# A change to a kernel

A Trainium2 kernel in raw Bass for eight cores. Each change is traced through the code before it is run; then its result is given, and at the end why.

## The inputs

From the reference program:

~~~python
kernel_name = 'mk_sandwich_d1_jaxref_1024_98165c'
def setup_inputs(seed: int = 0):
    np.random.seed(seed)
    _w = jnp.asarray
    def _L0_attn_setup():
        import jax, jax.numpy as jnp
        import numpy as np
        DIM = 1024
        STATE_DIM = 256
        SEL_HIDDEN = 512
        BATCH = 4
        SEQ = 4096
        key = jax.random.key(seed)
        ks = jax.random.split(key, 6)
        x = jax.random.normal(ks[0], (BATCH, SEQ, DIM), dtype=jnp.float32)
        W_in = jax.random.normal(ks[1], (STATE_DIM, DIM), dtype=jnp.float32) / np.sqrt(DIM)
        W_sel_in = jax.random.normal(ks[2], (SEL_HIDDEN, DIM), dtype=jnp.float32) / np.sqrt(DIM)
        W_sel_out = jax.random.normal(ks[3], (4 * STATE_DIM, SEL_HIDDEN), dtype=jnp.float32) / np.sqrt(SEL_HIDDEN)
        W_out = jax.random.normal(ks[4], (DIM, STATE_DIM), dtype=jnp.float32) / np.sqrt(STATE_DIM)
        d_param = jnp.ones((STATE_DIM,), dtype=jnp.float32)
        return {'x': x, 'W_in': W_in, 'W_sel_in': W_sel_in, 'W_sel_out': W_sel_out, 'W_out': W_out, 'd_param': d_param}
    _L0_attn_in = _L0_attn_setup()
    def _L0_ffn_setup():
        import jax, jax.numpy as jnp
        import numpy as np
        B, S, D_MODEL, D_HIDDEN = (4, 2048, 1024, 4096)
        def act_quant(x):
            scale = 127.0 / jnp.clip(jnp.max(jnp.abs(x), axis=-1, keepdims=True), 1e-05)
            return jnp.clip(jnp.round(x * scale), -128, 127) / scale
        def weight_quant(w):
            scale = 1.0 / jnp.clip(jnp.mean(jnp.abs(w)), 1e-05)
            return jnp.clip(jnp.round(w * scale), -1, 1) / scale
        def bit_linear(x, w):
            xq = x + jax.lax.stop_gradient(act_quant(x) - x)
            wq = w + jax.lax.stop_gradient(weight_quant(w) - w)
            return jnp.einsum('bsd,hd->bsh', xq, wq)
        def depthwise_conv1d(x_bcl, w, b):
            y = jax.lax.conv_general_dilated(x_bcl, w, window_strides=(1,), padding=[(1, 1)], dimension_numbers=('NCH', 'OIH', 'NCH'), feature_group_count=x_bcl.shape[1])
            return y + b[None, :, None]
        key = jax.random.key(seed)
        ks = jax.random.split(key, 5)
        lim1 = 1.0 / np.sqrt(D_MODEL)
        lim2 = 1.0 / np.sqrt(D_HIDDEN)
        limc = 1.0 / np.sqrt(3.0)
        return {'x': jax.random.normal(ks[0], (B, S, D_MODEL), dtype=jnp.float32), 'w1': jax.random.uniform(ks[1], (D_HIDDEN, D_MODEL), jnp.float32, -lim1, lim1), 'conv_w': jax.random.uniform(ks[2], (D_HIDDEN, 1, 3), jnp.float32, -limc, limc), 'conv_b': jax.random.uniform(ks[3], (D_HIDDEN,), jnp.float32, -limc, limc), 'w2': jax.random.uniform(ks[4], (D_MODEL, D_HIDDEN), jnp.float32, -lim2, lim2)}
    _L0_ffn_in = _L0_ffn_setup()
    _d = {
        "L0_attn_x": _L0_attn_in["x"],
        "L0_attn_W_in": _L0_attn_in["W_in"],
        "L0_attn_W_sel_in": _L0_attn_in["W_sel_in"],
        "L0_attn_W_sel_out": _L0_attn_in["W_sel_out"],
        "L0_attn_W_out": _L0_attn_in["W_out"],
        "L0_attn_d_param": _L0_attn_in["d_param"],
        "L0_ffn_w1": _L0_ffn_in["w1"],
        "L0_ffn_conv_w": _L0_ffn_in["conv_w"],
        "L0_ffn_conv_b": _L0_ffn_in["conv_b"],
        "L0_ffn_w2": _L0_ffn_in["w2"],
    }
    _x0 = _d["L0_attn_x"]
    _d["L0_attn_x"] = jax.random.normal(jax.random.fold_in(jax.random.key(seed), 1), (8, 4096, 1024), dtype=_x0.dtype)
    del _x0
    return _d
~~~

## The kernel

This version passes the check below. Parts that the changes do not touch are left out, as marked.

~~~python
import numpy as np
import concourse.bass as bass
import concourse.mybir as mybir
from contextlib import ExitStack
from concourse.bass_utils import run_bass_kernel_spmd
from concourse.alu_op_type import AluOpType as OP
# ... lines 7 to 12 stand in the diff
T_TOK = 4096
HD = 4096
NST = 256
SEL = 512
EPS = 1e-5
RC = 12582912.0
NG = 32
NB = 16
NF = 8
# ... lines 22 to 24 left out
NW = 32 * NF
NHALF = NG + 7
NSLOT = NW + 32 + LAG + 8
SEMS = (
    ["cst", "idb", "dp2", "wa0", "wa1", "wa2", "wa3", "wa4", "sm0", "sm1", "sm2", "womr", "wom", "wout"]
    + ["xl%d" % k for k in range(NXS)] + ["xo%d" % k for k in range(NXS)]
    + ["wp%d" % k for k in range(8)] + ["wc%d" % k for k in range(4)]
    + ["asum", "grd", "sgn", "wsr", "wmm", "wm1", "wmr", "cw", "mmm", "mS"]
# ... lines 33 to 43 stand in the diff
            + [t for p in range(29) for t in ((1, p), (2, p + 3))]
            + [(1, p) for p in range(29, 32)] + [(3, p) for p in range(32)])
ORDER = weight_order()
# ... lines 47 to 53 left out
def weight_steps():
    at, k = {}, 0
    for H in range(NHALF):
        for pos in "abcd":
            if (H < NG + 3 if pos in "ab" else H < 8 if pos == "c" else H < 8 or H % 2 and H < NG):
# ... lines 59 to 63 left out
def build_program():
    nc = bass.Bass("TRN2", target_bir_lowering=False)
    x_h = nc.dram_tensor("x", [T_TOK, D], F32, kind="ExternalInput").ap()
# ... lines 67 to 75 left out
    out_h = nc.dram_tensor("out", [T_TOK, D], F32, kind="ExternalOutput").ap()
    x2_h = nc.dram_tensor("x2c", [T_TOK, D], F32, kind="Internal").ap()
# ... lines 78 to 80 left out
    def sb(name, cols, dt):
        at = place[0]
        place[0] = at + (cols * size[dt] + 31) // 32 * 32
        return nc.alloc_sbuf_tensor_at(name, [128, cols], dt, offset=at)
# ... lines 85 to 88 left out
    identb = sb("identb", 128, BF16)
    ones = sb("ones", 128, F32)
    dp2 = sb("dp2", 2, F32)
# ... lines 92 to 97 stand in the diff
    meanS = sb("meanS", NG + 1, F32)
    sm = sb("sm", 256, F32)
# ... lines 100 to 130 left out
    h4 = sb("h4", NH4 * 512, BF16)
    xqT = [xqT0, sb("xqT1", 4096, BF16)]
# ... lines 133 to 140 stand in the diff
    kqB = sb("kqB", D, F32)
    xqmB = sb("xqmB", D, BF16)
# ... lines 143 to 148 stand in the diff
    assert max(a_end, b_end) <= nc.sbuf_usable_end, (a_end, b_end, nc.sbuf_usable_end)
    col = {}
    def sc(name, k=0, n=1):
        if (name, k) not in col:
            col[(name, k)] = sum(c for _, c in col.values()), n
            assert col[(name, k)][0] + n <= 256
        c, n = col[(name, k)]
        return sm[:, c:c + n]
    ps = lambda name, cols: st_.enter_context(nc.psum_tensor(name, [128, cols], F32))
    with st_:
        S = {s: st_.enter_context(nc.semaphore(s)) for s in SEMS}
        pF = ps("pF", 2048)
        pO = ps("pO", 1024)
        pT0 = ps("pT0", 512)
        pT1 = ps("pT1", 512)
        pT0b = pT0.ap().bitcast(BF16).rearrange("p (k t) -> p k t", k=8)
        pT1b = pT1.ap().bitcast(BF16).rearrange("p (k t) -> p k t", k=8)
# ... lines 166 to 170 left out
        nhalf = consts[:, 1:2]
# ... lines 172 to 174 left out
        bankW1 = [pO[:, 0:512], pO[:, 512:1024]]
        pairW2 = [pF[:, 0:1024], pF[:, 1024:2048]]
# ... lines 177 to 184 left out
        def pair(n):
            return h4[:, 512 * ring(n - 1):512 * ring(n - 1) + 1024]
# ... lines 187 to 206 left out
        def sync_program(e):
# ... lines 208 to 219 left out
            def issue(a, b):
                for k in range(a, min(b, len(ORDER))):
# ... lines 222 to 225 left out
                    if k == 99:
                        e.wait_ge(S["xq"], 4)
# ... lines 228 to 240 left out
            for H in range(NHALF):
                s = half(H)
                load_x(H + 2)
                if s["gx"] is not None:
                    g = s["gx"]
                    e.wait_ge(S["x2"], g + 1)
                    e.dma_start(out=x2_h[128 * g:128 * (g + 1), :], in_=slot(g)[:, 0:D]).then_inc(
# ... lines 248 to 251 left out
            for nm, v in ATT_END + ATT_DMA:
                e.wait_ge(S[nm], v)
            def load_x2q(g):
                if g >= NG:
                    return
                if g >= 6:
# ... lines 258 to 265 stand in the diff
                    e.wait_ge(S["fo"], G - 1)
                elif G == 0:
                    e.wait_ge(S["x2z"], 1)
                e.dma_start(out=x2r[G % 2][p0:p1, 0:D], in_=x2_h[r0:r0 + p1 - p0, :]).then_inc(
# ... lines 270 to 275 stand in the diff
            load_x2q(4)
            load_x2q(5)
            for n in range(NSLOT):
                m = n - 32 - LAG
# ... lines 280 to 298 stand in the diff
            for n in range(2):
                e.wait_ge(S["wa%d" % (3 + n)], 16)
                e.reduce_sum(sc("wom", n), wo_f[n][:, :], AX).then_inc(S["womr"], 1)
                e.wait_ge(S["womr"], n + 1)
                e.tensor_scalar(sc("wom", n), sc("wom", n), -1.0 / D, None, OP.mult).then_inc(S["wom"], 1)
            def mean_end(k):
                e.wait_ge(S["wmm"], k + 1)
                e.tensor_scalar(wcons[:, 2 * k:2 * k + 1], pT0[:, 0:1], 1.0 / (D * HD), 1e-5,
                                OP.mult, OP.max).then_inc(S["wm1"], 1)
                e.wait_ge(S["wm1"], k + 1)
                e.reciprocal(wcons[:, 2 * k + 1:2 * k + 2], wcons[:, 2 * k:2 * k + 1]).then_inc(S["wmr"], 1)
                if k == 0:
                    e.wait_ge(S["sm1"], 16)
                    e.tensor_scalar(cwt[:, :], cwt[:, :], wcons[:, 0:1], None, OP.mult).then_inc(S["cw"], 1)
            def ln3_max(g, src):
                e.tensor_reduce(sc("mx", g % 2), src[:, 0:D], AX, OP.max,
                                apply_absolute_value=True).then_inc(S["mx"], 1)
            def ln3_fin(g):
                k = g % 2
                mx, r3, mab, inv, a1, g1 = [sc(n, k) for n in ("mx", "r3", "mab", "inv", "a1", "g1")]
                e.wait_ge(S["mx"], g + 1)
                e.tensor_scalar(mab, mx, r3, 1e-5, OP.mult, OP.max)._wait_ge(S["r3"], g + 1).then_inc(S["mab"], 1)
                e.reciprocal(inv, mab)._wait_ge(S["mab"], g + 1).then_inc(S["inv"], 1)
# ... lines 322 to 329 stand in the diff
                s = half(H)
                for k in range(2):
# ... lines 332 to 336 left out
                if H < NG:
                    X, raw = slot(H), sc("bn1", H % 2, 12)
                    if H >= 2:
                        e.wait_ge(S["st1"], H - 1)
                    e.bn_stats(raw[:, 0:6], X[:, 0:512])._wait_ge(S["xl%d" % (H % NXS)], 16 * (H // NXS + 1))
                    e.bn_stats(raw[:, 6:12], X[:, 512:1024]).then_inc(S["st1a"], 1)
                    e.bn_aggr(X[:, D:D + 2], raw)._wait_ge(S["st1a"], H + 1).then_inc(S["st1"], 1)
                if s["go"] is not None:
                    g = s["go"]
                    raw, mv = sc("bn2", 0, 12), sc("m2", g % 2, 2)
                    if g:
                        e.wait_ge(S["st2"], g)
                    e.bn_stats(raw[:, 0:6], pO[:, 0:512])._wait_ge(S["po"], g + 1)
                    e.bn_stats(raw[:, 6:12], pO[:, 512:1024]).then_inc(S["st2a"], 1)
                    e.bn_aggr(mv, raw)._wait_ge(S["st2a"], g + 1).then_inc(S["st2"], 1)
                if s["gT"] is not None:
                    g = s["gT"]
                    b, i = g // 2, g % 2
                    dst = xinT[b % 2].ap().rearrange("p (k t) -> p k t", k=8)[:, :, 128 * i:128 * (i + 1)]
                    if b >= 2 and i == 0:
                        e.wait_ge(S["psel"], b - 1)
                    e.tensor_copy(dst, pT0b[:, :, :])._wait_ge(S["T1"], g + 1).then_inc(S["t1"], 1)
                if s["gk"] is not None:
                    quant_x(s["gk"], kqA, xqmA)
                for pos in "ab":
# ... lines 362 to 368 left out
                if s["br"] is not None:
# ... lines 370 to 374 left out
                    e.tensor_tensor(bu[:, :], bcg[:, 0:512], u[:, :], OP.mult)._wait_ge(
                        S["au"], b + 1).then_inc(S["vbu"], 1)
                    e.scalar_tensor_tensor(ad[:, 512:1024], ad[:, 512:1024], 1.0, u[:, :], OP.add,
                                           OP.mult).then_inc(S["vdu"], 1)
                    e.wait_ge(S["va"], b + 1)
                    for n in range(2):
                        init = 0.0 if b == 0 else ho[:, 256 * n + 255:256 * n + 256]
                        e.tensor_tensor_scan(h[:, 256 * n:256 * (n + 1)], ad[:, 256 * n:256 * (n + 1)],
                                             bu[:, 256 * n:256 * (n + 1)], init, OP.mult, OP.add)._wait_ge(
                            S["vbu"], b + 1).then_inc(S["vh"], 1)
                    e.tensor_tensor(ch[:, :], bcg[:, 512:1024], h[:, :], OP.mult)._wait_ge(
# ... lines 386 to 391 left out
                    e.scalar_tensor_tensor(y[:, 0:256], ad[:, 512:768], dp2[:, 0:1], ch[:, 0:256], OP.mult, OP.add)
                    e.scalar_tensor_tensor(y[:, 256:512], ad[:, 768:1024], dp2[:, 1:2], ch[:, 256:512],
                                           OP.mult, OP.add).then_inc(S["vy"], 1)
                if s["go"] is not None:
                    g = s["go"]
                    X = slot(g)
                    e.wait_ge(S["xn"], g + 1)
                    e.scalar_tensor_tensor(X[:, 0:D], pO[:, :], sc("r2", g % 2), X[:, 0:D], OP.mult,
                                           OP.add)._wait_ge(S["r2"], g + 1).then_inc(S["x2"], 1)
# ... lines 401 to 406 left out
                if H == NG + 2:
                    e.tensor_scalar(meanS[:, :], pT1[:, 0:NG + 1], -1.0, None, OP.mult)._wait_ge(
                        S["mmm"], 1).then_inc(S["mS"], 1)
            for nm, v in ATT_END + ATT_DMA:
                e.wait_ge(S[nm], v)
            def cols4(name, f):
                return sc(name, f % 2, 4)
# ... lines 414 to 420 stand in the diff
                                OP.mult).then_inc(S["qm"], 1)
            def quant_rnd(m):
                e.tensor_scalar(piece(m), piece(m), RC, -RC, OP.add, OP.add)._wait_ge(
                    S["qm"], m + 1).then_inc(S["q"], 1)
            def conv0(n):
                c, o = n % 32, n - NH4
                if n % 4 == 0:
                    e.wait_ge(S["re"], n // 4 + 1)
                if o >= 0:
                    e.wait_ge(S["w2"], 32 * (o // 32) + 24 + (o % 32) // 4 + 1)
                e.tensor_scalar(h43[:, ring(n), :], hp3[:, n % 8, 0:512], cwt[:, 3 * c:3 * c + 1],
                                cbt[:, c:c + 1], OP.mult, OP.add)._wait_ge(S["ev"], n + 1).then_inc(S["c0"], 1)
            def conv2(n):
                c = n % 32
                e.scalar_tensor_tensor(h43[:, ring(n), :], hp3[:, n % 8, 2:514], cwt[:, 3 * c + 2:3 * c + 3],
                                       h43[:, ring(n), :], OP.mult, OP.add)._wait_ge(
                    S["c0"], n + 1).then_inc(S["c2"], 1)
            def conv1(n):
# ... lines 439 to 462 stand in the diff
                e.tensor_scalar(mab, mab, 1e-5, None, OP.max)._wait_ge(S["sc1"], f + 1).then_inc(S["sc2"], 1)
# ... lines 464 to 477 stand in the diff
            for n in range(NSLOT):
                m = n - 32 - LAG
                f1, s1 = n // 32, n % 32
                if s1 == 4 and 1 <= f1 <= NF:
                    f = f1 - 1
                    if f >= 2:
                        e.wait_ge(S["q"], 32 * (f - 1))
                    e.tensor_copy(bc2[f % 2][:, :], pT1[:, :])._wait_ge(S["bcm"], f + 1).then_inc(S["bc2"], 1)
                g, r = 4 + n // 8, n % 8
                if g < NG:
                    if r == 1:
                        e.wait_ge(S["xq%d" % (g % 2)], 16 * ((g - 4) // 2 + 1))
                        ln3_max(g, x2q[g % 2])
                    if r == 3:
                        ln3_fin(g)
                    if r == 4:
                        quant_x(g, kqB, xqmB)
                cv = n - 1 if 0 <= n - 1 < NW else None
                mq = m + 1 if 0 <= m + 1 < NW else None
                mx = n - 3 if n % 2 == 0 and 0 <= n - 3 < NW else None
                if mq is not None:
                    quant_mul(mq)
# ... lines 500 to 512 stand in the diff
                    absmax_comb(f1 - 1)
                if s1 == 3 and 1 <= f1 <= NF:
                    scales(f1 - 1)
                if n == 31:
                    e.wait_ge(S["sgn"], 64)
# ... lines 518 to 524 stand in the diff
                    e.tensor_tensor(X0, hs4[:, (NF - 1) % 2, :, 0], cw3[:, :, 0], OP.mult).then_inc(S["lv"], 1)
                    e.tensor_tensor(X1, hs4[:, (NF - 1) % 2, :, 1], cw3[:, :, 1], OP.mult).then_inc(S["lv"], 1)
                    e.tensor_tensor(X0, X0, cbt[:, :], OP.add)._wait_ge(S["lv"], 1).then_inc(S["lv"], 1)
                    e.tensor_tensor(X0, X0, X1, OP.add)._wait_ge(S["lv"], 3).then_inc(S["lv"], 1)
                    e.wait_ge(S["la"], 1)
                    e.tensor_reduce(sc("mxx"), X0, AX, OP.max, apply_absolute_value=True).then_inc(S["lv"], 1)
                    m1, i1, s1_, g1 = [sc(c)[0:1, :] for c in ("mabx", "invx", "scx", "g2x")]
                    e.tensor_reduce(m1, pT0[0:1, 0:128], AX, OP.max)._wait_ge(S["lp"], 1).then_inc(S["lv"], 1)
                    e.tensor_scalar(m1, m1, 1e-5, None, OP.max)._wait_ge(S["lv"], 6).then_inc(S["lv"], 1)
                    e.reciprocal(i1, m1)._wait_ge(S["lv"], 7).then_inc(S["lv"], 1)
                    e.tensor_scalar(g1, m1, wcons[0:1, 2:3], 1.0 / 127.0, OP.mult, OP.mult).then_inc(S["lg"], 1)
                    e.tensor_scalar(s1_, i1, 127.0, None, OP.mult)._wait_ge(S["lv"], 8).then_inc(S["lv"], 1)
# ... lines 537 to 549 stand in the diff
                e.activation(dst, kwb(j)[:, :], AF.Sign, bias=nrc, saturate=False)._wait_ge(
                    S["grd"], j + 1).then_inc(S["sgn"], 1)
            n_sq = [0]
# ... lines 553 to 569 left out
            def ln3_sq(g, src, jk):
# ... lines 571 to 574 left out
                e.activation(jk[:, :], src[:, 0:D], AF.Square, accum_out=sc("ssq", g % 2)).then_inc(S["sq"], 1)
            def quant_k(g, src, kq):
                if g:
                    e.wait_ge(S["xq"], g)
                e.activation(kq[:, :], src[:, 0:D], AF.Identity, bias=rcc, scale=sc("a1", g % 2))._wait_ge(
                    S["a1"], g + 1).then_inc(S["k"], 1)
            def quant_Tev(g, dst, bank):
                e.activation(dst.rearrange("p (k t) -> p k t", k=8), bank[:, :, :], AF.Identity)._wait_ge(
                    S["T2"], g + 1).then_inc(S["t2"], 1)
            for H in range(NHALF):
# ... lines 585 to 588 left out
                if s["gq"] is not None:
                    quant_Tev(s["gq"], xqT0[:, D * s["gq"]:D * (s["gq"] + 1)], pT0b)
# ... lines 591 to 605 left out
                if H < NG:
# ... lines 607 to 609 left out
                    e.activation(xn[H % 2][:, :], slot(H)[:, 0:D], AF.Identity, scale=sc("r1", H % 2))._wait_ge(
# ... lines 611 to 619 left out
                if s["bg"] is not None:
# ... lines 621 to 623 left out
                    e.activation(ad[:, :], pF[:, 1024:2048], AF.Tanh, scale=0.5)._wait_ge(
# ... lines 625 to 627 left out
            for nm, v in ATT_END + ATT_DMA:
                e.wait_ge(S[nm], v)
            def tap1(n):
                c = n % 32
                if n >= 3:
                    e.wait_ge(S["cv"], n - 2)
                if n % 4 == 0:
                    e.wait_ge(S["re"], n // 4 + 1)
                e.activation(bt[n % 3][:, :], hp3[:, n % 8, 1:513], AF.Identity,
                             scale=cwt[:, 3 * c + 1:3 * c + 2])._wait_ge(S["ev"], n + 1).then_inc(S["bt"], 1)
            def silu(n):
                e.activation(pair(n), pair(n), AF.Silu)._wait_ge(S["cv"], n + 1).then_inc(S["si"], 1)
            def evac(n):
                if n >= 8:
                    e.wait_ge(S["c2"], n - 7)
                    e.wait_ge(S["bt"], n - 7)
                    if n % 4 == 0:
# ... lines 645 to 656 stand in the diff
                    tap1(n - 1)
                if n % 2 == 1 and 0 <= n - 2 < NW:
                    silu(n - 2)
                if n < NW:
                    evac(n)
                g, r = 4 + n // 8, n % 8
                if g < NG:
                    if r == 1:
                        e.wait_ge(S["xq%d" % (g % 2)], 16 * ((g - 4) // 2 + 1))
# ... lines 666 to 681 stand in the diff
                e.wait_ge(S["wsr"], i + 1)
                e.matmul(pT0[:, 0:1], ones[:, :], wsum[:, 64 * i + 32:64 * i + 33], start=True,
                         stop=True).then_inc(S["wmm"], 1)
            def quant_T(g, xqm, bank):
                e.wait_ge(S["xq"], g + 1)
                for c in range(8):
                    t = e.transpose(bank[:, c, :], xqm[:, 128 * c:128 * (c + 1)], identb[:, :])
                t.then_inc(S["T2"], 1)
            for H in range(NHALF):
                s = half(H)
                if s["go"] is not None:
# ... lines 693 to 699 left out
                    for n in range(2):
                        for jj in range(2):
                            t = e.matmul(pO[:, 512 * jj:512 * (jj + 1)],
                                         y[:, 256 * n + 128 * i:256 * n + 128 * (i + 1)],
                                         woutT[:, 1024 * n + 512 * jj:1024 * n + 512 * (jj + 1)],
                                         start=(n == 0), stop=(n == 1))
                    t.then_inc(S["po"], 1)
                if s["gT"] is not None:
# ... lines 708 to 711 left out
                    if 10 <= H <= 13:
                        e.wait_ge(S["t2"], H - 9)
# ... lines 714 to 722 left out
                for pos in "ab":
                    k = WSTEP.get((H, pos))
                    if k is not None and ORDER[k] in ((0, 31), (2, 31)):
                        e.wait_ge(S["t1"], H if H <= NG else NG)
                        if 9 <= H <= 12:
                            e.wait_ge(S["t2"], H - 8)
                        mean_mm(ORDER[k][0] // 2)
                    if pos == "a" and s["bu"] is not None:
# ... lines 731 to 736 left out
                        for n in range(2):
                            for k in range(8):
                                t = e.matmul(pT1[:, 256 * n:256 * (n + 1)],
# ... lines 740 to 751 left out
                    if pos == "a" and s["bg"] is not None:
# ... lines 753 to 755 left out
                        for at, order, nm in ((0, (2, 3, 4, 5), "pbc"), (1024, (0, 1, 6, 7), "pad")):
                            if at and b:
                                e.wait_ge(S["aad"], b)
                            for gi, m in enumerate(order):
# ... lines 760 to 763 left out
                            t.then_inc(S[nm], 1)
                for pos in "cd":
                    k = WSTEP.get((H, pos))
                    if k is not None and ORDER[k] in ((0, 31), (2, 31)):
# ... lines 768 to 774 stand in the diff
                    e.matmul(pT1[:, 0:NG + 1], wrap[:, :], nmean[:, 0:NG + 1], start=False, stop=True).then_inc(
                        S["mmm"], 1)
            for nm, v in ATT_END + ATT_DMA:
                e.wait_ge(S[nm], v)
            def w1_mm(n):
# ... lines 780 to 786 stand in the diff
                    t = e.matmul(bankW1[n % 2], w1q[:, HD * k + 128 * c:HD * k + 128 * (c + 1)], xT[:, :, k, :],
                                 start=(k == 0), stop=(k == 7))
                t.then_inc(S["w1"], 1)
            def w2_mm(m):
                f, g, j = m // 32, (m % 32) // 8, m % 8
                G = m // 8
                pb = pairW2[G % 2]
# ... lines 794 to 796 left out
                if G >= 2 and j == 0:
                    e.wait_ge(S["fa"], G - 1)
                for c in range(4 * j, 4 * j + 4):
                    for jj in range(2):
                        t = e.matmul(pb[:, 512 * jj:512 * (jj + 1)], h43[:, ring(32 * f + c), 128 * g:128 * (g + 1)],
                                     w2q[:, D * c + 512 * jj:D * c + 512 * (jj + 1)],
                                     start=(c == 0), stop=(c == 31))
                t.then_inc(S["w2"], 1)
            for n in range(NSLOT):
                m = n - 32 - LAG
                f1, s1 = n // 32, n % 32
                if n < NW:
                    w1_mm(n)
                if s1 == 3 and 1 <= f1 <= NF:
                    f = f1 - 1
                    e.wait_ge(S["am"], f + 1)
                    if f:
                        e.wait_ge(S["sc1"], f)
                    for g in range(4):
                        t = e.transpose(pT0b[:, g, :], amax[:, 128 * g:128 * (g + 1)], identb[:, :])
                    t.then_inc(S["amT"], 1)
                if s1 == 4 and 1 <= f1 <= NF:
# ... lines 819 to 848 stand in the diff
                    e.matmul(pT0[0:1, 0:128], sc("mxx"), identf[:, :], start=True, stop=True).then_inc(S["lp"], 1)
                    e.wait_ge(S["lv"], 9)
                    e.wait_ge(S["bc2"], NF - 1)
                    e.matmul(pT1[:, 0:1], ones[0:1, :], sc("scx")[0:1, :], start=True, stop=True).then_inc(S["lp"], 1)
        def gpsimd_program(e):
            e.memset(consts[:, 0:1], RC).then_inc(S["cst"], 1)
            e.memset(consts[:, 1:2], -0.5).then_inc(S["cst"], 1)
            e.memset(consts[:, 3:4], -RC).then_inc(S["cst"], 1)
# ... lines 857 to 863 stand in the diff
            e.dma_start(out=winT[:, :], in_=winT_h[:, :]).then_inc(S["wa0"], 16)
            e.dma_start(out=wselT[:, :], in_=wselT_h[:, :]).then_inc(S["wa1"], 16)
            e.dma_start(out=wsoT[:, :], in_=wsoT_h[:, :]).then_inc(S["wa2"], 16)
            def weight(k):
# ... lines 868 to 882 left out
                scale = wcons[:, 1:2] if h == 1 else wcons[:, 3:4]
                e.tensor_scalar(kwb(j)[:, :], stage(k)[:, :], scale, rcc, OP.mult, OP.add).then_inc(S["grd"], 1)
            def ln3_chain(g):
                k = g % 2
                e.tensor_scalar(sc("e3", k), sc("ssq", k), 1.0 / D, EPS, OP.mult, OP.add)._wait_ge(
                    S["sq"], g + 1).then_inc(S["e3"], 1)
                e.tensor_tensor(sc("r3", k), sc("e3", k), nhalf, OP.pow)._wait_ge(S["e3"], g + 1).then_inc(S["r3"], 1)
            for H in range(NHALF):
                s = half(H)
                if H < NG:
                    X, k, nm = slot(H), H % 2, nmean[:, H + 1:H + 2]
                    e.tensor_scalar(sc("e1", k), X[:, D + 1:D + 2], EPS, None, OP.add)._wait_ge(
                        S["st1"], H + 1).then_inc(S["e1"], 1)
                    e.tensor_scalar(nm, X[:, D:D + 1], -1.0, None, OP.mult).then_inc(S["nm"], 1)
                    e.tensor_tensor(sc("r1", k), sc("e1", k), nhalf, OP.pow)._wait_ge(
                        S["e1"], H + 1).then_inc(S["r1"], 1)
                if s["go"] is not None:
                    g = s["go"]
                    k = g % 2
                    e.tensor_scalar(sc("e2", k), sc("m2", k, 2)[:, 1:2], EPS, None, OP.add)._wait_ge(
                        S["st2"], g + 1).then_inc(S["e2"], 1)
                    e.tensor_tensor(sc("r2", k), sc("e2", k), nhalf, OP.pow)._wait_ge(
                        S["e2"], g + 1).then_inc(S["r2"], 1)
                if H < NG:
                    e.tensor_scalar(X[:, 0:D], X[:, 0:D], nm, one1, OP.add, OP.mult)._wait_ge(
                        S["nm"], H + 1).then_inc(S["cen"], 1)
# ... lines 909 to 913 left out
                    if (H, pos) in WSTEP:
                        weight(WSTEP[(H, pos)])
# ... lines 916 to 942 stand in the diff
                if n < NW and n % 4 == 0:
                    s = n // 4
                    f, c, b = s // 8, 4 * (s % 8), 4 * (s % 2)
                    if s >= 2:
                        e.wait_ge(S["c2"], 4 * s - 4)
                        e.wait_ge(S["bt"], 4 * s - 4)
                    if f:
                        e.wait_ge(S["sv"], s - 7)
                    else:
                        e.wait_ge(S["hsz"], 1)
                    e.tensor_copy(hp3[:, b:b + 4, 0:2], hs4[:, (f + 1) % 2, c:c + 4, :]).then_inc(S["re"], 1)
# ... lines 954 to 957 left out
                if n < NW and n % 4 == 3:
                    s = n // 4
                    f, c, b = s // 8, 4 * (s % 8), 4 * (s % 2)
                    if f:
                        e.wait_ge(S["re"], s - 7)
# ... lines 963 to 973 stand in the diff
                sync_program(e)
            @block.vector
# ... lines 976 to 987 left out
def _host_layout(inputs):
# ... lines 989 to 997 left out
    w1 = np.asarray(inputs["L0_ffn_w1"], f32)
    w2 = np.asarray(inputs["L0_ffn_w2"], f32)
# ... lines 1000 to 1002 left out
    return {
# ... lines 1004 to 1007 left out
        "w1T": fm(np.ascontiguousarray(w1.T), 8),
        "w2T": fm(np.ascontiguousarray(w2.T), 32),
# ... lines 1010 to 1024 left out
~~~

## The check

Each version is built for the chip and then run in the instruction-level simulator with its race detector on. The run must end, and the outputs must be finite and agree with the reference within bounds. A version can fail by a data race, a semaphore race, a deadlock, NaN or inf, wrong values, a read of memory that it has not written, or a refusal by the build. The simulator fills memory that was never written with NaN and refuses most reads of bytes that still belong to an earlier tile.

## Change 1, to the kernel above

~~~diff
--- before.py
+++ after.py
@@ -7,6 +7,7 @@
 F32 = mybir.dt.float32
 BF16 = mybir.dt.bfloat16
 F8 = mybir.dt.float8e4
+U16 = mybir.dt.uint16
 AF = mybir.ActivationFunctionType
 AX = mybir.AxisListType.X
 D = 1024
@@ -33,11 +34,11 @@
     + ["st1a", "st1", "e1", "nm", "r1", "cen", "xn", "T1", "t1", "pu", "psel", "au", "selh", "pbc", "pad",
        "abc", "aad", "va", "vbu", "vdu", "vh", "vch", "vy", "po", "st2a", "st2", "e2", "r2", "x2"]
     + ["mx", "sq", "e3", "r3", "mab", "inv", "a1", "k", "xq", "T2", "t2"]
-    + ["hsz", "xq0", "xq1", "x2z", "x2l0", "x2l1", "ot0", "ot1"]
-    + ["w1", "ev", "re", "sv", "bt", "c0", "c2", "cv", "si", "mmP", "mmN", "amc", "am", "amT", "sc1", "sc2",
+    + ["tq%d" % k for k in range(4)] + ["hsz", "xq0", "xq1", "x2z", "x2lx", "x2l0", "x2l1", "ot0", "ot1"]
+    + ["w1", "ev", "re", "sv", "bt", "c0", "c2", "cv", "si", "ab", "mm", "am", "amT", "sc1", "sc2",
        "sc3", "g2", "s2", "bcm", "bc2", "qm", "q", "w2", "fsa", "fs", "fc1", "fc2", "fc3", "fc4", "fc5", "fc",
        "fa", "fo"]
-    + ["lv", "la", "lp", "lg"]
+    + ["lv", "la", "lp", "lg", "lw", "lc", "ls", "lf", "lx", "lo", "fh"]
 )
 def weight_order():
     return ([(0, p) for p in range(32)] + [(2, p) for p in range(3)]
@@ -92,6 +93,7 @@
     cwt = sb("cwt", 96, F32)
     cbt = sb("cbt", 32, F32)
     wcons = sb("wcons", 4, F32)
+    sel4 = sb("sel4", 1, F32)
     consts = sb("consts", 8, F32)
     wsum = sb("wsum", 128, F32)
     nmean = sb("nmean", NG + 2, F32)
@@ -133,8 +135,8 @@
     hp = sb("hp", 8 * 514, BF16)
     hs = sb("hs", 2 * 32 * 2, BF16)
     bt = [sb("bt%d" % k, 512, BF16) for k in range(3)]
-    accP = sb("accP", 1024, BF16)
-    accN = sb("accN", 1024, BF16)
+    acc = sb("acc", 1024, BF16)
+    mag = sb("mag", 1024, BF16)
     amax = sb("amax", 512, BF16)
     bc2 = [sb("bc2_%d" % k, 512, BF16) for k in range(2)]
     x2q = [sb("x2q%d" % k, D, F32) for k in range(2)]
@@ -143,6 +145,8 @@
     junkB = sb("junkB", D, BF16)
     hx = sb("hx", 64, F32)
     hxq = sb("hxq", 32, BF16)
+    yl = kqB
+    yx, x2x = x2q
     yev = [sb("yev%d" % k, D, F32) for k in range(2)]
     x2r = [sb("x2r%d" % k, D, F32) for k in range(2)]
     b_end = place[0]
@@ -258,8 +262,15 @@
                     e.wait_ge(S["k"], g - 1)
                 e.dma_start(out=x2q[g % 2][:, :], in_=x2_h[128 * g:128 * (g + 1), :]).then_inc(
                     S["xq%d" % (g % 2)], 16)
+            def group_T(g):
+                e.wait_ge(S["xq"], g + 1)
+                if g >= 8:
+                    e.wait_ge(S["w1"], 32 * (g // 4 - 1))
+                dst = xqT[g // 4 % 2][:, D * (g % 4):D * (g % 4 + 1)]
+                e.dma_start_transpose(out=dst.rearrange("p (k t) -> p k t", k=8), in_=xqmB[:, :]).then_inc(
+                    S["tq%d" % (g % 4)], 16)
             def load_x2(G):
-                if G > NG:
+                if G >= NG:
                     return
                 p0, p1, r0 = rows(G)
                 if G >= 2:
@@ -270,6 +281,12 @@
                     S["x2l%d" % (G % 2)], 16)
             def store(G):
                 p0, p1, r0 = rows(G)
+                if G == NG - 1:
+                    for i in range(2):
+                        e.wait_ge(S["fh"], i + 1)
+                        e.dma_start(out=out_h[r0:r0 + 128, 512 * i:512 * (i + 1)],
+                                    in_=yev[G % 2][:, 512 * i:512 * (i + 1)]).then_inc(S["ot%d" % i], 16)
+                    return
                 e.wait_ge(S["fo"], G + 1)
                 e.dma_start(out=out_h[r0:r0 + p1 - p0, :], in_=yev[G % 2][p0:p1, :]).then_inc(
                     S["ot%d" % (G % 2)], 16)
@@ -280,19 +297,26 @@
                 g, r = 4 + n // 8, n % 8
                 if g < NG and r == 3:
                     load_x2q(g + 2)
+                if g < NG and r == 5:
+                    group_T(g)
                 if WATT + n < len(ORDER):
                     weight(WATT + n)
+                if n == NW + 2:
+                    e.wait_ge(S["k"], NG)
+                    e.dma_start(out=x2x[0:1, 0:D], in_=x2_h[T_TOK - 1:T_TOK, :]).then_inc(S["x2lx"], 16)
+                if n == NW + 31:
+                    e.wait_ge(S["lo"], 1)
+                    e.dma_start(out=out_h[T_TOK - 1:T_TOK, :], in_=yx[0:1, 0:D]).then_inc(S["ot0"], 16)
                 if n == 32:
                     load_x2(0)
                     load_x2(1)
                 if m >= 11 and m % 8 == 3 and (m - 11) // 8 < NG:
                     store((m - 11) // 8)
                     load_x2((m - 11) // 8 + 2)
-            store(NG)
-            e.wait_ge(S["ot0"], 16 * 17)
+            e.wait_ge(S["ot0"], 16 * 18)
             e.wait_ge(S["ot1"], 16 * 16)
         def vector_program(e):
-            e.wait_ge(S["cst"], 9)
+            e.wait_ge(S["cst"], 14)
             e.tensor_copy(identb[:, :], identf[:, :]).then_inc(S["idb"], 1)
             e.wait_ge(S["sm0"], 16)
             e.tensor_scalar_mul(dp2[:, :], dp2[:, :], 0.5).then_inc(S["dp2"], 1)
@@ -322,8 +346,10 @@
                 e.tensor_scalar(g1, mab, 1.0 / 127.0, None, OP.mult)
                 e.tensor_scalar(a1, r3, inv, 127.0, OP.mult, OP.mult)._wait_ge(S["inv"], g + 1).then_inc(S["a1"], 1)
             def quant_x(g, kq, xqm):
-                if g:
+                if 1 <= g <= 4:
                     e.wait_ge(S["T2"], g)
+                elif g:
+                    e.wait_ge(S["tq%d" % ((g - 1) % 4)], 16 * ((g - 1) // 4))
                 e.tensor_scalar(xqm[:, :], kq[:, :], -RC, sc("g1", g % 2), OP.add, OP.mult)._wait_ge(
                     S["k"], g + 1).then_inc(S["xq"], 1)
             for H in range(NHALF):
@@ -414,7 +440,6 @@
             def quant_mul(m):
                 f, g, j = m // 32, (m % 32) // 8, m % 8
                 if g == 0:
-                    e.wait_ge(S["mmN"], (32 * f + 4 * j + 4) // 2)
                     e.wait_ge(S["bc2"], f + 1)
                 e.tensor_tensor(piece(m), piece(m),
                                 bc2[f % 2][:, 128 * g:128 * (g + 1)].unsqueeze(1).to_broadcast([128, 4, 128]),
@@ -439,24 +464,27 @@
                 e.wait_ge(S["bt"], n + 1)
                 e.tensor_tensor(h43[:, ring(n), :], h43[:, ring(n), :], bt[n % 3][:, :], OP.add)._wait_ge(
                     S["c2"], n + 1).then_inc(S["cv"], 1)
-            def minmax(n, acc, o, name):
-                i = (n + 1) // 2
-                e.wait_ge(S["si"], i)
-                if n % 32 == 1:
-                    if n >= 32:
-                        e.wait_ge(S["am"], n // 32)
-                    e.tensor_copy(acc[:, :], pair(n)).then_inc(S[name], 1)
-                else:
-                    e.tensor_tensor(acc[:, :], acc[:, :], pair(n), o)._wait_ge(S[name], i - 1).then_inc(S[name], 1)
+            def absmax_abs(n):
+                f, i = n // 32, n % 32 // 2
+                e.wait_ge(S["si"], (n + 1) // 2)
+                if i == 0 and f:
+                    e.wait_ge(S["am"], f)
+                dst = mag if i else acc
+                if n >= 3:
+                    e.wait_ge(S["mm"], 15 * f + max(i - 1, 0))
+                e.tensor_scalar(dst.ap().bitcast(U16), pair(n).bitcast(U16), 0x7FFF, None,
+                                OP.bitwise_and).then_inc(S["ab"], 1)
+            def absmax_max(n):
+                f, i = n // 32, n % 32 // 2
+                if i:
+                    e.wait_ge(S["mm"], 15 * f + i - 1)
+                    e.tensor_tensor(acc[:, :], acc[:, :], mag[:, :], OP.max)._wait_ge(
+                        S["ab"], (n + 1) // 2).then_inc(S["mm"], 1)
             def absmax_comb(f):
-                e.wait_ge(S["mmP"], 16 * (f + 1))
-                e.wait_ge(S["mmN"], 16 * (f + 1))
-                e.scalar_tensor_tensor(accP[:, :], accN[:, :], -1.0, accP[:, :], OP.mult, OP.max).then_inc(
-                    S["amc"], 1)
                 if f:
                     e.wait_ge(S["amT"], f)
-                e.tensor_tensor(amax[:, :], accP[:, 0:512], accP[:, 512:1024], OP.max)._wait_ge(
-                    S["amc"], f + 1).then_inc(S["am"], 1)
+                e.tensor_tensor(amax[:, :], acc[:, 0:512], acc[:, 512:1024], OP.max)._wait_ge(
+                    S["mm"], 15 * (f + 1)).then_inc(S["am"], 1)
             def scales(f):
                 mab, inv, s2, g2 = [cols4(n, f) for n in ("mab2", "inv2", "sc2", "g2")]
                 e.tensor_reduce(mab, pT0b[:, 0:4, :], AX, OP.max)._wait_ge(S["amT"], f + 1).then_inc(S["sc1"], 1)
@@ -464,14 +492,14 @@
                 e.reciprocal(inv, mab)._wait_ge(S["sc2"], f + 1).then_inc(S["sc3"], 1)
                 e.tensor_scalar(g2, mab, wcons[:, 2:3], 1.0 / 127.0, OP.mult, OP.mult).then_inc(S["g2"], 1)
                 e.tensor_scalar(s2, inv, 127.0, None, OP.mult)._wait_ge(S["sc3"], f + 1).then_inc(S["s2"], 1)
-            def fin_stats(G, p):
-                raw, mv = sc("bnF", 0, 12)[0:p, :], sc("mF", 0, 2)[0:p, :]
+            def fin_stats(G):
+                raw, mv = sc("bnF", 0, 12), sc("mF", 0, 2)
                 pb = pairW2[G % 2]
-                e.wait_ge(S["w2"], 8 * G + 8 if G < NG else NW + 1)
+                e.wait_ge(S["w2"], 8 * G + 8)
                 if G:
                     e.wait_ge(S["fs"], G)
-                e.bn_stats(raw[:, 0:6], pb[0:p, 0:512])
-                e.bn_stats(raw[:, 6:12], pb[0:p, 512:1024]).then_inc(S["fsa"], 1)
+                e.bn_stats(raw[:, 0:6], pb[:, 0:512])
+                e.bn_stats(raw[:, 6:12], pb[:, 512:1024]).then_inc(S["fsa"], 1)
                 if G:
                     e.wait_ge(S["fc"], G)
                 e.bn_aggr(mv, raw)._wait_ge(S["fsa"], G + 1).then_inc(S["fs"], 1)
@@ -500,13 +528,13 @@
                 if cv is not None:
                     conv0(cv)
                 if mx is not None:
-                    minmax(mx, accP, OP.max, "mmP")
+                    absmax_abs(mx)
                 if mq is not None:
                     quant_rnd(mq)
                 if cv is not None:
                     conv2(cv)
                 if mx is not None:
-                    minmax(mx, accN, OP.min, "mmN")
+                    absmax_max(mx)
                 if cv is not None:
                     conv1(cv)
                 if s1 == 2 and 1 <= f1 <= NF:
@@ -518,7 +546,7 @@
                 if n == 0:
                     e.memset(x2r[0][0:1, :], 0.0).then_inc(S["x2z"], 1)
                 if m >= 8 and m % 8 == 0 and m // 8 - 1 < NG:
-                    fin_stats(m // 8 - 1, 128)
+                    fin_stats(m // 8 - 1)
                 if n == NW + 2:
                     X0, X1 = hx[:, 0:32], hx[:, 32:64]
                     e.wait_ge(S["sv"], NW // 4)
@@ -537,13 +565,24 @@
                     e.tensor_copy(sc("mxx"), pT1[:, 0:1])._wait_ge(S["lp"], 2).then_inc(S["lv"], 1)
                     e.tensor_scalar(X0, X0, sc("mxx"), RC, OP.mult, OP.add)._wait_ge(S["lv"], 10).then_inc(S["lv"], 1)
                     e.tensor_scalar(hxq[:, :], X0, -RC, None, OP.add)._wait_ge(S["lv"], 11).then_inc(S["lv"], 1)
-            fin_stats(NG, 1)
+                if n == NW + 25:
+                    raw, mv = sc("bnX", 0, 12)[0:1, :], sc("mX", 0, 2)[0:1, :]
+                    e.bn_stats(raw[:, 0:6], pT0[0:1, :])._wait_ge(S["ls"], 1)
+                    e.bn_stats(raw[:, 6:12], pT1[0:1, :]).then_inc(S["lv"], 1)
+                    e.bn_aggr(mv, raw)._wait_ge(S["lv"], 13).then_inc(S["lv"], 1)
+                if n == NW + 40:
+                    G = NG - 1
+                    e.wait_ge(S["x2l1"], 16 * (G // 2 + 1))
+                    for i in range(2):
+                        h = slice(512 * i, 512 * (i + 1))
+                        e.tensor_tensor(yev[1][:, h], yev[1][:, h], x2r[1][:, h], OP.add)._wait_ge(
+                            S["fa"], NG + i).then_inc(S["fh"], 1)
         def scalar_program(e):
             for n in range(2):
                 e.wait_ge(S["wom"], n + 1)
                 e.activation(woutT[:, D * n:D * (n + 1)], wo_f[n][:, :], AF.Identity, bias=sc("wom", n)).then_inc(
                     S["wout"], 1)
-            e.wait_ge(S["cst"], 9)
+            e.wait_ge(S["cst"], 14)
             e.wait_ge(S["wout"], 2)
             def sign(j):
                 dst = w1q[:, D * j:D * (j + 1)] if j < 32 else w2q[:, D * (j - 32):D * (j - 31)]
@@ -645,12 +684,13 @@
                         e.wait_ge(S["sv"], n // 4 - 1)
                 e.activation(hp3[:, n % 8, 2:514], bankW1[n % 2], AF.Identity)._wait_ge(
                     S["w1"], n + 1).then_inc(S["ev"], 1)
-            def fin_apply(G, p):
+            def fin_apply(G):
                 k = G % 2
                 if G >= 2:
                     e.wait_ge(S["ot%d" % k], 16 * (G // 2))
-                e.activation(yev[k][0:p, :], pairW2[k][0:p, :], AF.Identity, bias=sc("bF", k)[0:p, :],
-                             scale=sc("rF", k)[0:p, :])._wait_ge(S["fc"], G + 1).then_inc(S["fa"], 1)
+                for h in (slice(0, 512), slice(512, 1024)) if G == NG - 1 else (slice(0, 1024),):
+                    e.activation(yev[k][:, h], pairW2[k][:, h], AF.Identity, bias=sc("bF", k),
+                                 scale=sc("rF", k))._wait_ge(S["fc"], G + 1).then_inc(S["fa"], 1)
             for n in range(NSLOT):
                 m = n - 32 - LAG
                 if 0 <= n - 1 < NW:
@@ -666,16 +706,18 @@
                         ln3_sq(g, x2q[g % 2], junkB)
                     if r == 3:
                         quant_k(g, x2q[g % 2], kqB)
-                    if r == 6:
-                        if g >= 8:
-                            e.wait_ge(S["w1"], 32 * (g // 4 - 1))
-                        quant_Tev(g, xqT[g // 4 % 2][:, D * (g % 4):D * (g % 4 + 1)], pT1b)
                 weight(WATT + n)
                 if m >= 10 and m % 8 == 2 and (m - 10) // 8 < NG:
-                    fin_apply((m - 10) // 8, 128)
+                    fin_apply((m - 10) // 8)
                 if n == NW + 2:
                     e.activation(hx[:, 0:32], hx[:, 0:32], AF.Silu)._wait_ge(S["lv"], 4).then_inc(S["la"], 1)
-            fin_apply(NG, 1)
+                if n == NW + 16:
+                    e.activation(yl[:, :], pO[:, :], AF.Identity)._wait_ge(S["lw"], 1).then_inc(S["lc"], 1)
+                if n == NW + 27:
+                    for i, bank in enumerate((pT0, pT1)):
+                        e.activation(yx[0:1, 512 * i:512 * (i + 1)], bank[0:1, :], AF.Identity,
+                                     bias=sc("bX")[0:1, :], scale=sc("rX")[0:1, :])._wait_ge(
+                            S["lf"], 6).then_inc(S["lx"], 1)
         def tensor_program(e):
             e.wait_ge(S["idb"], 1)
             def mean_mm(i):
@@ -768,7 +810,7 @@
                         e.wait_ge(S["t1"], H)
                         mean_mm(ORDER[k][0] // 2)
                 if H == NG + 2:
-                    e.wait_ge(S["cst"], 9)
+                    e.wait_ge(S["cst"], 14)
                     e.wait_ge(S["nm"], NG)
                     e.wait_ge(S["au"], NB)
                     e.matmul(pT1[:, 0:NG + 1], shift[:, :], nmean[:, 1:NG + 2], start=True, stop=False)
@@ -780,7 +822,11 @@
                 f, c = n // 32, n % 32
                 xT = xqT[f % 2].ap().rearrange("p (g k t) -> p g k t", g=4, k=8)
                 if c == 0:
-                    e.wait_ge(S["t2"], 4 * f + 4)
+                    if f == 0:
+                        e.wait_ge(S["t2"], 4)
+                    else:
+                        for i in range(4):
+                            e.wait_ge(S["tq%d" % i], 16 * f)
                 if n >= 2:
                     e.wait_ge(S["ev"], n - 1)
                 for k in range(8):
@@ -819,30 +865,31 @@
                     f = f1 - 1
                     s2 = sc("sc2", f % 2, 4)
                     e.wait_ge(S["s2"], f + 1)
-                    e.wait_ge(S["t2"], min(4 + (n - 6) // 8 + 1, NG))
+                    if f:
+                        e.wait_ge(S["bc2"], f)
                     for g in range(4):
                         t = e.matmul(pT1[:, 128 * g:128 * (g + 1)], s2[:, g:g + 1].to_broadcast([128, 128]),
                                      identf[:, :], start=True, stop=True)
                     t.then_inc(S["bcm"], 1)
                 if 0 <= m < NW:
                     w2_mm(m)
-                if m == NW:
-                    pb = pairW2[NG % 2]
+                if n == NW + 15:
                     e.wait_ge(S["lv"], 12)
-                    e.wait_ge(S["fa"], NG - 1)
-                    for c in range(32):
-                        for jj in range(2):
-                            t = e.matmul(pb[0:1, 512 * jj:512 * (jj + 1)], hxq[:, c:c + 1],
+                    e.wait_ge(S["ev"], NW)
+                    for jj in range(2):
+                        for c in range(32):
+                            q = 32 * (c % 4)
+                            t = e.matmul(pO[q:q + 1, 512 * jj:512 * (jj + 1)], hxq[:, c:c + 1],
                                          w2q[:, D * c + 512 * jj:D * c + 512 * (jj + 1)],
-                                         start=(c == 0), stop=(c == 31))
-                    t.then_inc(S["w2"], 1)
-                g, r = 4 + n // 8, n % 8
-                if g < NG and r == 5:
-                    if g > 4:
-                        e.wait_ge(S["t2"], g)
-                    if s1 == 5 and f1 >= 1:
-                        e.wait_ge(S["bc2"], f1)
-                    quant_T(g, xqmB, pT1b)
+                                         start=(c < 4), stop=(c >= 28))
+                    t.then_inc(S["lw"], 1)
+                if n == NW + 23:
+                    e.wait_ge(S["lc"], 1)
+                    e.wait_ge(S["bc2"], NF)
+                    e.wait_ge(S["lv"], 10)
+                    for i, bank in enumerate((pT0, pT1)):
+                        t = e.matmul(bank[0:1, :], sel4[:, 0:1], yl[:, 512 * i:512 * (i + 1)], start=True, stop=True)
+                    t.then_inc(S["ls"], 1)
                 if n == NW + 2:
                     e.wait_ge(S["lv"], 5)
                     e.wait_ge(S["sc1"], NF - 1)
@@ -857,7 +904,11 @@
             e.memset(nmean[:, 0:1], 0.0).then_inc(S["cst"], 1)
             e.memset(nmean[:, NG + 1:NG + 2], 0.0).then_inc(S["cst"], 1)
             e.memset(ones[:, :], 1.0).then_inc(S["cst"], 1)
-            e.wait_ge(S["cst"], 6)
+            e.memset(sel4[:, :], 0.0).then_inc(S["cst"], 1)
+            e.wait_ge(S["cst"], 7)
+            for q in range(4):
+                e.memset(sel4[32 * q:32 * q + 1, :], 1.0).then_inc(S["cst"], 1)
+                e.wait_ge(S["cst"], 8 + q)
             for t, base in ((identf, 0), (shift, -1), (wrap, 127)):
                 e.affine_select(t[:, :], ones[:, :], [[1, 128]], OP.is_equal, 0.0, base=base,
                                 channel_multiplier=-1).then_inc(S["cst"], 1)
@@ -916,27 +967,24 @@
             for nm, v in ATT_END + ATT_DMA:
                 e.wait_ge(S[nm], v)
             e.memset(hs4[:, 1, :, :], 0.0).then_inc(S["hsz"], 1)
-            def fin_chain(G, p):
+            def fin_chain(G):
                 f, g, k = G // 4, G % 4, G % 2
-                g2 = sc("g2x")[0:1, :] if G == NG else sc("g2", f % 2, 4)[:, g:g + 1]
-                mv = sc("mF", 0, 2)[0:p, :]
-                eF, rs, rF, bF = [sc(n, k)[0:p, :] for n in ("eF", "rsF", "rF", "bF")]
-                if G == NG:
-                    e.wait_ge(S["lg"], 1)
+                g2, mv = sc("g2", f % 2, 4)[:, g:g + 1], sc("mF", 0, 2)
+                eF, rs, rF, bF = [sc(n, k) for n in ("eF", "rsF", "rF", "bF")]
                 if G >= 2:
                     e.wait_ge(S["fa"], G - 1)
                 e.wait_ge(S["fs"], G + 1)
                 e.tensor_scalar(eF, mv[:, 1:2], g2, g2, OP.mult, OP.mult).then_inc(S["fc1"], 1)
                 e.tensor_scalar(eF, eF, EPS, None, OP.add)._wait_ge(S["fc1"], G + 1).then_inc(S["fc2"], 1)
-                e.tensor_tensor(rs, eF, nhalf[0:p, :], OP.pow)._wait_ge(S["fc2"], G + 1).then_inc(S["fc3"], 1)
+                e.tensor_tensor(rs, eF, nhalf, OP.pow)._wait_ge(S["fc2"], G + 1).then_inc(S["fc3"], 1)
                 e.tensor_scalar(rF, rs, g2, None, OP.mult)._wait_ge(S["fc3"], G + 1).then_inc(S["fc4"], 1)
-                e.tensor_scalar(bF, mv[:, 0:1], rF, meanS[0:p, G:G + 1], OP.mult, OP.subtract)._wait_ge(
+                e.tensor_scalar(bF, mv[:, 0:1], rF, meanS[:, G:G + 1], OP.mult, OP.subtract)._wait_ge(
                     S["fc4"], G + 1).then_inc(S["fc5"], 1)
                 e.tensor_scalar(bF, bF, -1.0, None, OP.mult)._wait_ge(S["fc5"], G + 1).then_inc(S["fc"], 1)
-            def fin_add(G, p):
+            def fin_add(G):
                 k = G % 2
                 e.wait_ge(S["x2l%d" % k], 16 * (G // 2 + 1))
-                e.tensor_tensor(yev[k][0:p, :], yev[k][0:p, :], x2r[k][0:p, 0:D], OP.add)._wait_ge(
+                e.tensor_tensor(yev[k][:, :], yev[k][:, :], x2r[k][:, 0:D], OP.add)._wait_ge(
                     S["fa"], G + 1).then_inc(S["fo"], 1)
             for n in range(NSLOT):
                 m = n - 32 - LAG
@@ -963,11 +1011,24 @@
                     e.tensor_copy(hs4[:, f % 2, c:c + 4, :], hp3[:, b:b + 4, 512:514])._wait_ge(
                         S["ev"], 4 * s + 4).then_inc(S["sv"], 1)
                 if m >= 8 and m % 8 == 0 and m // 8 - 1 < NG:
-                    fin_chain(m // 8 - 1, 128)
-                if m >= 10 and m % 8 == 2 and (m - 10) // 8 < NG:
-                    fin_add((m - 10) // 8, 128)
-            fin_chain(NG, 1)
-            fin_add(NG, 1)
+                    fin_chain(m // 8 - 1)
+                if m >= 10 and m % 8 == 2 and (m - 10) // 8 < NG - 1:
+                    fin_add((m - 10) // 8)
+                if n == NW + 25:
+                    g2, mv = sc("g2x")[0:1, :], sc("mX", 0, 2)[0:1, :]
+                    eX, rX, bX = [sc(c)[0:1, :] for c in ("eX", "rX", "bX")]
+                    e.wait_ge(S["lg"], 1)
+                    e.tensor_scalar(eX, mv[:, 1:2], g2, g2, OP.mult, OP.mult)._wait_ge(S["lv"], 14).then_inc(S["lf"], 1)
+                    e.tensor_scalar(eX, eX, EPS, None, OP.add)._wait_ge(S["lf"], 1).then_inc(S["lf"], 1)
+                    e.tensor_tensor(rX, eX, nhalf[0:1, :], OP.pow)._wait_ge(S["lf"], 2).then_inc(S["lf"], 1)
+                    e.tensor_scalar(rX, rX, g2, -1.0, OP.mult, OP.mult)._wait_ge(S["lf"], 3).then_inc(S["lf"], 1)
+                    e.tensor_scalar(bX, mv[:, 0:1], rX, meanS[0:1, NG:NG + 1], OP.mult, OP.add)._wait_ge(
+                        S["lf"], 4).then_inc(S["lf"], 1)
+                    e.tensor_scalar(rX, rX, -1.0, None, OP.mult)._wait_ge(S["lf"], 5).then_inc(S["lf"], 1)
+                if n == NW + 28:
+                    e.wait_ge(S["x2lx"], 16)
+                    e.tensor_tensor(yx[0:1, 0:D], yx[0:1, 0:D], x2x[0:1, 0:D], OP.add)._wait_ge(
+                        S["lx"], 2).then_inc(S["lo"], 1)
         with nc.Block() as block:
             @block.sync
             def _(e):
~~~

### Trace

1. Hunks in order.
   - U16 added. Semaphores: `tq0..3`, `x2lx`, `ab`, `mm`, `lw`, `lc`, `ls`, `lf`, `lx`, `lo`, `fh` in; `mmP`, `mmN`, `amc` out.
   - `sel4` [128,1]; `acc`/`mag` replace `accP`/`accN`; `yl = kqB`; `yx, x2x = x2q`.
   - SP: `group_T` DMA transposes; `load_x2` stops at G=31; `store(31)` in halves; a row load on `x2lx`; a row store on `ot0`; the final `ot0` wait is 16*18.
   - DVE: `quant_x` waits on `tq`; absmax by bit mask; `fin_stats` only for full groups; last-row statistics at NW+25; two half adds at NW+40.
   - ACT: `fin_apply(31)` in halves, FFN `quant_Tev` gone, `yl` copy, `yx`. PE: last-row matmuls into `pO`, then `pT0`/`pT1`; FFN `quant_T` gone.
   - Pool: `sel4` fill, `fin_chain`/`fin_add` narrowed, last-row chain and add.

2. `cst`. Six memsets plus `sel4` give 7, four row memsets give 11, three `affine_select` give 14. The `wait_ge(S["cst"], 7)` precedes the row memsets, and `8 + q` follows each. All printed waits read 14. Closed.

3. `tq`. Can `quant_x` overwrite `xqmB` under a running transpose? g=4 waits T2>=4 (attention groups 0..3). g=5 waits tq0>=16, which is group 4. g=9 waits tq0>=32, group 8; g=31 waits tq2>=16*7, group 30. Each transpose is fully landed first.
   Destination: g=8 writes `xqT[0]` after w1>=32, all of f=0; g=12 writes `xqT[1]` after w1>=64. `w1_mm` for f=1 waits all four `tq` at 16, groups 4..7; f=7 waits 112, groups 28..31. The transposes all come from SP, so there is one crossbar stream; 2-byte dtype, 128 partitions, SBUF destination fit the constraints the Trainium skill gives in "DMA: Bandwidth & Descriptors".

4. Could SP deadlock? Group 8 goes at n=37 and needs w1=32, reached by PE at n=31. PE n=64 needs group 11, issued at n=61. No cycle here.

5. Absmax. n=1 (f=0, i=0) writes `acc`. n=3 writes `mag` with mm>=0, and its max waits ab>=2, so both operands are there. n=5 rewrites `mag` after mm>=1, the previous read. n=31: i=15, max brings mm to 15; `absmax_comb(0)` in the same slot (n=34) waits 15. n=33 waits am>=1 and mm>=15 before it rewrites `acc`. f=7: 120 at the end. The mask on uint16 is exact in raw-bit mode.
   The removed `mmN` wait of `quant_mul`: bc2 >= f+1 comes from bcm, amT, am, mm, ab, so every read of the old data precedes the in-place scaling.

6. `pT1` without `t2`. `bcm` now waits bc2>=f, the reader of the previous broadcast. At NW+4 the earlier single-column `pT1` content was read by the copy that makes lv 10; s2 comes from later DVE instructions of NW+3. Ordered.

7. Last-row matmuls. PE at NW+15 waits lv 12 and ev=NW, so `pO` is evacuated. q runs 0, 32, 64, 96; c<4 starts each quadrant once per bank, c>=28 ends each. Groups in different quadrants of a bank are independent, per the Trainium skill's PSUM page. ACT copies all 128 partitions; the unused rows hold finite old w1 outputs and meet zeros in `sel4`. `kqB` last had reader `quant_x(31)`, covered by xq=32 through tq and PE's w1. Then PE NW+23 waits lc, bc2=8, lv>=10 before it writes `pT0`/`pT1`. DVE statistics lv 13, 14; Pool lf 1..6; ACT reads after lf 6, hence after DVE. No bank conflict.

8. `x2x` load waits k=32, past every reader of `x2q`; `yx` is written after lf 6. `yx` add waits x2lx and lx=2; the store waits lo. Data is ordered.

9. Counters of `fa`: G=31 makes 32 and 33; the halves wait 32 and 33. `fo` ends at 31 and `load_x2(31)` waits 30. `ot1`: 15 odd stores plus one half, 16. `ot0`: 16 even stores (0..30), one `yx` store, one half, 18. The totals match.

10. Is the `ot0` count still unambiguous before the end? `fin_apply(30)` executes `e.wait_ge(S["ot%d" % k], 16 * (G // 2))`, that is ot0>=240, meaning stores 0,2,..,28 have been read out of `yev[0]`. The new line at n=NW+31, `e.dma_start(out=out_h[T_TOK - 1:T_TOK, :], in_=yx[0:1, 0:D]).then_inc(S["ot0"], 16)`, adds another 16 to it.
   LAG is not printed, but the first `quant_mul` runs at n=31+LAG and needs the bc2 copy of n=36, so LAG is at least 5. `fin_apply(30)` stands at m=250, n=NW+26+LAG, thus NW+31 or later, after ACT's NW+27 that feeds `lx` and `lo`. So the `yx` store needs nothing from that wait, and may be issued before ACT passes it.

11. Does something land store(28) before the `yx` store goes? SP waits fo, lo, k, never ot0 before the end. The lo chain goes Pool NW+28, ACT NW+27, lf, lv, PE; ACT's previous ot0 wait, `fin_apply(28)` at NW+10+LAG, asks only 224, store(26). With LAG near 6 store(28) is issued around NW+17, the `yx` store at NW+31, the wait around NW+32. Being on one SP queue does not order completions: the DMA page says completion is not FIFO per issuing engine, and warns of two DMAs in flight sharing one semaphore. So 224 plus part of store(28)'s 16 plus part of the `yx` store's 16 can meet 240, and ACT could overwrite `yev[0]` under store(28). With a larger LAG the `yx` store precedes store(28), and the same wait is still open to it.

12. The half of `store(31)` on `ot0` follows fh, so after `fin_apply(30)` passed; only the final wait sees it. DVE NW+40 needs fc of G=31, whose `fin_stats` is at NW+32+LAG, fine for LAG up to 8. With LAG unprinted, nothing printed shows a hang.

13. Weighing: the data paths close; the only open place is `ot0`, met by increments of two unordered DMAs at ACT's wait for 240. Real timing leaves many slots for store(28), so values would likely be right, but a race detector that works by order should report a semaphore race. The forecast is C, with a residual chance that the detector takes one queue's increments as ordered.

Verdict before the run: it fails with a semaphore race (chance of passing: 27 in 100).

### Result

The version failed with a semaphore race.

~~~text
SemaphoreRace: SP (I-794) increments semaphore 209:ot0 from 240 to 256 and is not ordered after Activation (I-6791)'s wait for it >= 240, which can be met by SP (I-786) (incremented it to 240) and also by this update: on hardware the wait may pass after either.
~~~

## Trying a fix

Steps 10 and 11 found it: `fin_apply(30)` on Activation waits for `ot0` >= 240, SP I-786 fits `store(28)` reaching 240, and I-794 fits the `yx` store reaching 256, ordered after neither. The row store needs a count that Activation never awaits; `x2lx` serves without another semaphore.

~~~diff
--- before.py
+++ after.py
@@ -307,5 +307,5 @@
                 if n == NW + 31:
                     e.wait_ge(S["lo"], 1)
-                    e.dma_start(out=out_h[T_TOK - 1:T_TOK, :], in_=yx[0:1, 0:D]).then_inc(S["ot0"], 16)
+                    e.dma_start(out=out_h[T_TOK - 1:T_TOK, :], in_=yx[0:1, 0:D]).then_inc(S["x2lx"], 16)
                 if n == 32:
                     load_x2(0)
@@ -314,5 +314,6 @@
                     store((m - 11) // 8)
                     load_x2((m - 11) // 8 + 2)
-            e.wait_ge(S["ot0"], 16 * 18)
+            e.wait_ge(S["x2lx"], 32)
+            e.wait_ge(S["ot0"], 16 * 17)
             e.wait_ge(S["ot1"], 16 * 16)
         def vector_program(e):
~~~

`ot0` keeps 16 even stores and one half, 17 in all; that half follows `fh` and so Activation's wait. The row store takes `x2lx` from 16 to 32 only after `lo`, which Pool raises past its wait for 16, and SP awaits 32 at the end. The remaining risk lies in the late slots, where an unprinted `LAG` above 8 would hang the half adds, or in wrong values that the first stop hid. Chance of passing: 87 in 100.

The patched version passed the check.

The pass bears out the forecast and shows that step 12's slots do not hang; the patched version was not run on a chip. The patch cures the fault: the row store keeps its slot, and its count on `x2lx` is raised only after Pool's wait there for 16. The `ot0` half of `store(31)` needs no mending, since `fh` orders it after `fin_apply(30)`.

## Why change 1 failed

The rule is that of an uncounted increment: it is safe when ordered after the wait, or after the increments that the wait counted; here it was ordered after neither. It comes from the message's "may pass after either", and from the Trainium skill's page "DMA: Bandwidth & Descriptors", by which two DMAs in flight on one semaphore can meet a wait early.

Before the change the last-row store also used `ot0`, but needed fo = 33. That needs the activation of `fin_apply(32)`, later on ACT than its printed waits on `ot0`.

On a chip. ACT could overwrite `yev[0]` under store(28). This was not run.

The trace in hindsight. The forecast before the run was right. Steps 10 and 11 decided it, and both hold in what they decide: the shared `ot0`, the wait for 240, store(28) as the fifteenth even store, and no path from that wait to the row store. LAG is not printed; the lower bound of 5 in step 10 follows from printed slots. Step 11's case of a larger LAG needs LAG of 20 or more, since in one slot the row store stands before `store`, while step 12 already puts the limit at 8; so store(28) is issued first, which fits the message's order. The result settles step 13's doubt: the detector does not take one queue's increments as ordered. The first run said nothing about step 12; the patched version ran to its end, so its slots do not hang.

To carry over. When a new DMA store increments a semaphore that other stores already count, check for each intermediate wait on it that the new store is ordered after that wait, or after the increments that the wait counts; the right final total does not show this.
